# A change to a kernel

A Trainium2 kernel in raw Bass. Each change is traced through the code before it is run; then its result is given, and at the end why.

## The inputs

The reference program's inputs, by name, type and shape:

~~~text
L0_attn_x: float32 [1, 2048, 512]
L0_attn_W_qkv: float32 [512, 1536]
L0_attn_b_qkv: float32 [1536]
L0_attn_W_out: float32 [512, 512]
L0_attn_b_out: float32 [512]
L0_ffn_W1: float32 [2048, 512]
L0_ffn_W2: float32 [512, 2048]
L0_ffn_W3: float32 [2048, 512]
L0_c: float32 [1, 512]
L0_wmod: float32 [512, 3072]
L1_attn_Wq: float32 [512, 512]
L1_attn_bq: float32 [512]
L1_attn_Wk: float32 [512, 512]
L1_attn_bk: float32 [512]
L1_attn_Wv: float32 [512, 512]
L1_attn_bv: float32 [512]
L1_attn_Wo: float32 [512, 512]
L1_attn_bo: float32 [512]
L1_ffn_gate_w: float32 [1408, 512]
L1_ffn_up_w: float32 [1408, 512]
L1_ffn_down_w: float32 [512, 1408]
L1_ffn_gate_s: float32 [1408]
L1_ffn_up_s: float32 [1408]
L1_ffn_down_s: float32 [512]
L1_c: float32 [1, 512]
L1_wmod: float32 [512, 3072]
~~~

## The kernel

This version passes the check below. Parts that the changes do not touch are left out, as marked.

~~~python
from contextlib import ExitStack
import concourse.bass as bass
from concourse import mybir
F32 = mybir.dt.float32
F32R = mybir.dt.float32r
BF16 = mybir.dt.bfloat16
ALU = mybir.AluOpType
ACT = mybir.ActivationFunctionType
AX_X = mybir.AxisListType.X
P = 128
S = 2048
D = 512
HEADS = 16
HD = D // HEADS
G = HEADS // 4
KT = D // P
T = S // P
NB = S // 512
TB = 512 // P
H0 = 2048
# ... lines 21 to 25 left out
BIASROW = 3 * HD
def build_program(nc, a, out):
    with ExitStack() as whole:
# ... lines 29 to 44 left out
        banks = whole.enter_context(nc.psum_tensor("banks", [P, 8, 512], F32))
        bank = [banks[:, i, :] for i in range(8)]
# ... lines 47 to 50 left out
        early = sb(whole, "early_weights", [P, KT * D])
# ... lines 52 to 59 left out
        w2_mixed = dram("w2_mixed", [H0, D])
# ... lines 61 to 70 left out
        class Norm:
# ... lines 72 to 89 left out
            def cols(self, b):
                at = 512 * (b % 2 if self.used else b)
                return slice(at, at + 512)
            def half_stats_vector(self, dve, b, half):
                for t in (2 * half, 2 * half + 1):
                    nc.vector.bn_stats(self.stats[:, t, :], self.src(b, t)).then_inc(self.stats_done, 1)
            def stats_vector(self, dve, b, halves=(0, 1)):
# ... lines 97 to 103 left out
                nc.vector.tensor_scalar(self.ve[:, q, :], self.mv[:, q, :, 1], LN_EPS, None,
                                        ALU.add).then_inc(self.stats_done, 1)
# ... lines 106 to 109 left out
            def z_vector(self, dve, b):
# ... lines 111 to 116 left out
                for t in range(TB):
                    nc.vector.tensor_scalar(self.z[:, b % self.zbufs, t, :], self.src(b, t), self.mv[:, q, t, 0:1],
                                            self.rstd[:, q, t:t + 1], ALU.subtract,
                                            ALU.mult).then_inc(self.z_ready, 1)
            def tensor(self, pe, b):
                pe.wait_ge(self.z_ready, TB * (b + 1))
                for k in range(KT):
# ... lines 124 to 126 left out
                    for t in range(TB):
                        last = nc.tensor.transpose(bank[i % 2][:, t * P:(t + 1) * P],
                                                   self.z[:, b % self.zbufs, t, k * P:(k + 1) * P], ident[:])
                    last.then_inc(self.turned, 1)
            def h_scalar(self, act, b):
                def hi(k):
# ... lines 133 to 136 left out
                    nc.scalar.copy(self.ht[0][:, k, self.cols(b)], self.h[:, i % 2, :]).then_inc(self.hi_ready, 1)
                for k in range(KT):
# ... lines 139 to 142 left out
                    nc.scalar.activation(self.h[:, i % 2, :], bank[i % 2][:], ACT.Identity,
# ... lines 144 to 147 left out
            def split_vector(self, dve, b):
                for k in range(KT):
                    i, cols = KT * b + k, self.cols(b)
                    if k % 2:
                        dve.wait_ge(self.h_ready, i + 1)
                        nc.vector.tensor_copy(self.ht[0][:, k, cols], self.h[:, i % 2, :]).then_inc(self.hi_ready, 1)
                    dve.wait_ge(self.hi_ready, i + 1)
                    nc.vector.tensor_tensor(self.ht[1][:, k, cols], self.h[:, i % 2, :],
                                            self.ht[0][:, k, cols], ALU.subtract).then_inc(self.ht_ready, 1)
        HALF = 6
        def product(dst, lhs, rhs, n, first=True, last=True, before=None, behind=None):
            for i in range(n):
# ... lines 160 to 163 left out
                nc.tensor.matmul(dst, lh, rh, start=(first and i == 0), stop=False)
                nc.tensor.matmul(dst, lh, rl, start=False, stop=False)
                mm = nc.tensor.matmul(dst, ll, rh, start=False, stop=(last and i == n - 1))
                if behind and i < n - 1:
                    behind(i)
            return mm
        with ExitStack() as ctx:
# ... lines 171 to 218 left out
            w_ready = sem(ctx, "w_ready")
# ... lines 220 to 224 left out
            PER = 2 * G + TB
# ... lines 226 to 239 left out
            tokens_b = sb(whole, "tokens_b", [P, T * D], side="right")
            ctx0 = tokens_b[:, :].rearrange("p (g t) -> p g t", g=G)
            QS = 4
            KS = 7
            PS = 4
# ... lines 245 to 247 left out
                    qst.append(sb(amem, f"qst{i}", [P, 4, 512], F32R))
                kst.append(sb(amem, f"kst{i}", [P, 4, 512], F32R))
            probs = sb(amem, "probs", [P, PS, 4, 512])
            pairs_own = sb(amem, "pairs_own", [P, 4, 512])
            pairs = [early_square, pairs_own]
# ... lines 253 to 259 stand in the diff
            q_loaded = [sem(ctx, f"q_loaded{i}") for i in range(QS)]
            max_stored = [sem(ctx, f"max_stored{i}") for i in range(QS)]
            ones_ready = sem(ctx, "ones_ready")
            max_mm = sem(ctx, "max_mm")
            max_read = sem(ctx, "max_read")
# ... lines 265 to 270 left out
            probs_read = sem(ctx, "probs_read")
            pair_ready = sem(ctx, "pair_ready")
            pairs_used = sem(ctx, "pairs_used")
            fin_step = sem(ctx, "fin_step")
            ctx_done = sem(ctx, "ctx_done")
            fw_loaded = sem(ctx, "fw_loaded")
            fw_step = sem(ctx, "fw_step")
            fw_stored = sem(ctx, "fw_stored")
# ... lines 279 to 287 stand in the diff
            slots = []
            for n in range(NQ):
                for i in range(tiles_of(n)):
                    if n and i == TURN_AFTER:
                        slots.append((n - 1, tiles_of(n - 1)))
                    slots.append((n, i))
            slots.append((NQ - 1, tiles_of(NQ - 1)))
            slot_at = {slot: at for at, slot in enumerate(slots)}
            turn_at = [slot_at[(n, tiles_of(n))] for n in range(NQ)]
# ... lines 297 to 301 left out
            QUADS = quads_before(NQ)
            def schedule():
                done, per_quad = PRELUDE, []
                goals = [(quads_before(n) - LEAD, turn_at[n] + 1) for n in range(1, NQ)]
                for q in range(QUADS):
                    free = max(n for n in range(NQ) if n < QS or quads_before(n - QS + 1) + AFTER_LOAD <= q)
                    limit = slot_at[(free + 1, 0)] if free + 1 < NQ else len(slots)
# ... lines 309 to 313 left out
            def max_bank(slot):
                return bank[6 + slot % 2 if slot < PRELUDE else slot % 3]
            max_of_quad = schedule()
            max_quads = 1 + max(q for q in range(QUADS) if len(max_of_quad[q]))
            WIDE_FROM = 4 * (max_quads + (-max_quads) % 3)
            def score_bank(sh):
                return bank[(3, 4, 5, 0, 1, 2)[(sh - WIDE_FROM) % 6] if sh >= WIDE_FROM else 3 + sh % 3]
            quad_of_turn = [next((q for q in range(QUADS) if turn_at[n] in max_of_quad[q]), -1) for n in range(NQ)]
            steps = [(n, i) for n in range(NQ) for i in range(2 * (n % NB + 1))]
# ... lines 323 to 331 stand in the diff
                dst = max_bank(slot)
                if i == 0:
                    pe.wait_ge(q_loaded[n % QS], 48 * (n // QS + 1))
                    pe.wait_ge(k_loaded[n % KS], 48 * (n // KS + 1))
                if slot == 0:
                    pe.wait_ge(mod_copied, len(VECTORS))
                    pe.wait_ge(mod_read, len(VECTORS))
                elif slot == PRELUDE:
# ... lines 340 to 343 left out
                elif slot >= PRELUDE + 3:
                    pe.wait_ge(max_read, slot - 2)
                if i == tiles_of(n):
                    pe.wait_ge(max_chain, n + 1)
                    nc.tensor.transpose(dst[0:4 * TB, 0:P], neg_max[:], ident[:]).then_inc(max_mm, 1)
                    return
                ht, c = divmod(i, j + 1)
                h, t = divmod(ht, TB)
                wide = 512 if c < j else max(P * (t + 1), 2 * P)
                mm = nc.tensor.matmul(dst[:, 0:wide], qst[n % QS][0:BIASROW, h, P * t:P * t + P],
                                      kst[(NB * g + c) % KS][0:BIASROW, h, 0:wide],
                                      start=True, stop=(c < j))
                if c == j:
                    at = P * t
                    mw = 2 * P if t == 0 else P
                    mm = nc.tensor.matmul(dst[:, at:at + mw], ident16[:], mask_queries[:, 0:mw],
                                          start=False, stop=True)
                mm.then_inc(max_mm, 1)
            def max_vector(dve, slot):
                n, i = slots[slot]
                g, j = divmod(n, NB)
                dve.wait_ge(max_mm, slot + 1)
                if i == tiles_of(n):
# ... lines 367 to 371 left out
                    nc.vector.tensor_tensor(max_rows[:, 1, :], turned_max, max_rows[:, 0, :].bitcast(F32),
                                            ALU.subtract).then_inc(max_read, 1)
                    dve.wait_ge(max_read, slot + 1)
                    dve.sem_inc(rows_ready, 1)
                    return
                ht, c = divmod(i, j + 1)
# ... lines 378 to 389 left out
            def qkv_sync(sp):
# ... lines 391 to 397 left out
                def load_x(b):
                    rows = slice(TB * b, TB * b + TB)
# ... lines 400 to 411 left out
                load_x(1)
                sp.dma_start(w_raw[1], tile_rows(a["w_qkv"][1])).then_inc(w_loaded[1], 16)
                sp.dma_start(w_raw[2], tile_rows(a["w_qkv"][2])).then_inc(w_loaded[2], 16)
                load_x(2)
                load_x(3)
# ... lines 417 to 422 stand in the diff
                        pool.wait_ge(norm.z_ready, TB * NB)
                        for i in range(2):
                            nc.gpsimd.memset(kst[i][BIASROW:BIASROW + 2, :, :].bitcast(F32), 1.0).then_inc(ones_ready, 1)
                            pool.wait_ge(ones_ready, i + 1)
                    hi, lo = ((q_hi, q_lo), (k_hi, k_lo))[m // G]
# ... lines 428 to 435 stand in the diff
                pool.wait_ge(gates_stored, 16)
                for i in range(2):
                    pool.wait_ge(qk_stored[i], 32 * NB * G)
            def qkv_tensor(pe):
                def modulate(q):
                    i, second = 2 + q // 2, q % 2
                    (sums if second else products)(i)
                def products(i):
# ... lines 444 to 449 left out
                    for k in range(KT):
                        mm = nc.tensor.matmul(bank[6][32 * k:32 * k + 32, :], cwide[:, l, k, :],
                                              wmod[i % 2][:, k, :], start=True, stop=True)
                    mm.then_inc(mod_mm, 1)
                def sums(i):
# ... lines 455 to 460 left out
                    if vec in (GA, GB):
                        mm = nc.tensor.matmul(bank[7][:], picks[:], mod_parts[:, i % 2, :], start=True, stop=True)
                    else:
                        for k in range(KT):
                            mm = nc.tensor.matmul(bank[7][:, k:k + 1], mod_parts[:, i % 2, P * k:P * k + P],
                                                  picks[:, 0:1], start=True, stop=True)
                    mm.then_inc(mod_sum, 1)
                def item(b, m):
                    cols = norm.cols(b)
# ... lines 470 to 474 left out
                    if b == 0 and m % G == 0 and m:
                        pe.wait_ge(w_ready, KT + m // G)
                    def chunk_ready(k):
                        pe.wait_ge(norm.ht_ready, KT * b + k + 1)
                        if b == 0:
                            pe.wait_ge(w_ready, k + 1)
                    if n >= 4:
                        pe.wait_ge(qkv_out, n - 3)
                    dst = bank[2 + n % 4][:]
                    if m < 2 * G:
                        i, c = m // G, slice(P * (m % G), P * (m % G) + P)
                        mm = product(dst, lambda k: (w_hi[:, i, k, c], w_lo[:, i, k, c]),
                                     lambda k: (ht_hi[:, k, cols], ht_lo[:, k, cols]), KT,
                                     before=chunk_ready if m == 0 else None, behind=maxima)
                    else:
                        at = cols.start + P * (m - 2 * G)
                        c = slice(at, at + P)
                        mm = product(dst, lambda k: (ht_hi[:, k, c], ht_lo[:, k, c]),
                                     lambda k: (w_hi[:, 2, k, :], w_lo[:, 2, k, :]), KT, behind=maxima)
                    mm.then_inc(qkv_done, 1)
# ... lines 495 to 501 left out
            def qkv_scalar(act):
# ... lines 503 to 506 left out
                def copy_parts(i):
# ... lines 508 to 510 left out
                    nc.scalar.copy(mod_parts[:, i % 2, :], bank[6][:]).then_inc(mod_copied, 1)
                def item(b, m):
# ... lines 513 to 520 left out
                    nc.scalar.activation(out_hi[:, e % 2, :], bank[2 + (PER * b + m) % 4][:], ACT.Identity,
# ... lines 522 to 543 left out
            def qkv_vector(dve):
# ... lines 545 to 548 left out
                def take_sum(i):
                    l, vec = VECTORS[i]
                    dve.wait_ge(mod_sum, i + 1)
                    if vec not in (GA, GB):
                        nc.vector.tensor_scalar(mod_cols[:, l, vec, :], bank[7][:, 0:KT],
                                                1.0 if vec in (CA, CB) else 0.0, None,
                                                ALU.add).then_inc(mod_read, 1)
# ... lines 556 to 560 left out
                    nc.vector.tensor_scalar(gate_sign, bank[7][:], 0.0, 2.0, ALU.is_ge, ALU.mult).then_inc(gate_step, 1)
                    nc.vector.tensor_scalar(gate_size[:], bank[7][:], -1.0, 0.25, ALU.mult, ALU.max).then_inc(gate_step, 1)
                    dve.wait_ge(gate_step, done + 2)
                    nc.vector.tensor_tensor(gate_size[:], bank[7][:], gate_size[:], ALU.max).then_inc(gate_step, 1)
                    dve.wait_ge(gate_step, done + 3)
                    nc.vector.scalar_tensor_tensor(out=gate_rows[:, l, int(vec == GB), :], in0=gate_sign,
                                                   scalar=-1.0, in1=gate_size[:], op0=ALU.add,
                                                   op1=ALU.mult).then_inc(gate_step, 1)
                    dve.wait_ge(gate_step, done + 4)
                    dve.sem_inc(mod_read, 1)
                def item(b, m):
# ... lines 572 to 574 left out
                    src = bank[2 + n % 4][:]
                    if m < 2 * G:
# ... lines 577 to 582 left out
                        nc.vector.scalar_tensor_tensor(out=out_lo[:, e % 2, :], in0=src,
                                                       scalar=bias_cols[:, m:m + 1], in1=out_hi[:, e % 2, :],
                                                       op0=ALU.add, op1=ALU.subtract).then_inc(qkv_out, 1)
                        dve.wait_ge(qkv_out, n + 1)
                        dve.sem_inc(qk_lo_ready, 1)
                    else:
# ... lines 589 to 591 left out
                        nc.vector.tensor_tensor(v[:, TB * b + m - 2 * G, :], src, bias_v[:],
                                                ALU.add).then_inc(qkv_out, 1)
# ... lines 594 to 596 left out
                def weights(i):
                    if i == 0:
                        for k in range(KT):
                            dve.wait_ge(w_hi_ready, k + 1)
                            nc.vector.tensor_tensor(w_lo[:, 0, k, :], w_raw[0][:, k, :], w_hi[:, 0, k, :],
                                                    ALU.subtract).then_inc(w_ready, 1)
                        return
                    dve.wait_ge(w_hi_ready, KT + i)
                    nc.vector.tensor_tensor(w_lo[:, i, :, :], w_raw[i], w_hi[:, i, :, :],
                                            ALU.subtract).then_inc(w_ready, 1)
# ... lines 607 to 626 left out
            def attend_sync(sp):
                def load(n):
                    g, j = divmod(n, NB)
                    cols = slice(512 * j, 512 * j + 512)
# ... lines 631 to 634 left out
                    elif n == 2:
                        sp.wait_ge(norm.turned, KT * NB)
                    elif n == 3:
# ... lines 638 to 640 left out
                    elif n == NB:
                        for i in range(2):
                            sp.wait_ge(qk_stored[i], 32 * NB * G)
                    for part, (qs, ks) in enumerate(((q_hi, k_hi), (q_hi, k_lo), (q_lo, k_hi))):
                        rows = slice(HD * part, HD * part + HD)
                        sp.dma_start(qst[n % QS][rows, :, :].bitcast(F32),
                                     qs[g, :, cols].rearrange("(h d) t -> d h t", h=4)).then_inc(q_loaded[n % QS], 16)
                        sp.dma_start(kst[n % KS][rows, :, :].bitcast(F32),
                                     ks[g, :, cols].rearrange("(h d) t -> d h t", h=4)).then_inc(k_loaded[n % KS], 16)
# ... lines 650 to 658 left out
                                 ).then_inc(max_stored[n % QS], 16)
                for n in range(3):
                    load(n)
                rows_of_max(0)
                load(3)
                loads = [(quads_before(n - QS + 1), 1, n) for n in range(QS, NQ)]
# ... lines 665 to 700 stand in the diff
                for i in range(2, KS):
# ... lines 702 to 716 stand in the diff
                def score(s, half, h):
                    n, i = steps[s]
                    g, j = divmod(n, NB)
                    kt = 2 * i + half
                    sh = 4 * (2 * s + half) + h
                    if i == half == h == 0:
                        pe.wait_ge(max_stored[n % QS], 16 * (n // QS + 1))
                        pe.wait_ge(ones_ready, n + 1 if n < 2 else KS + 1)
                    t = kt - TB * j
                    c0 = min(first_column(n, kt), 2 * P)
                    dst = score_bank(sh)
                    if WIDE_FROM + 3 <= sh < WIDE_FROM + 6:
                        pe.wait_ge(max_read, len(slots))
                    elif sh >= WIDE_FROM + 6:
                        pe.wait_ge(exp_done, sh - 5)
                    elif sh >= 3:
# ... lines 733 to 735 left out
                    ck, at = NB * g + kt // TB, P * (kt % TB)
                    mm = nc.tensor.matmul(dst[:, c0:512], kst[ck % KS][0:BIASROW + 2, h, at:at + P],
                                          qst[n % QS][0:BIASROW + 2, h, c0:512], start=True, stop=(t < 0))
                    if t >= 0:
                        mw = 2 * P if t == 3 else P
                        mm = nc.tensor.matmul(dst[:, c0:c0 + mw], ident16[:], mask_keys[:, 2 * P - mw:2 * P],
                                              start=False, stop=True)
                    mm.then_inc(score_mm, 1)
                def phase(s, half):
                    tiles = max_of_quad[2 * s + half]
                    for h in range(4):
                        score(s, half, h)
                        for slot in tiles[len(tiles) * h // 4:len(tiles) * (h + 1) // 4]:
# ... lines 749 to 759 stand in the diff
                    g, j = divmod(n, NB)
                    diagonal = not off_diagonal(s)
                    last = i == 2 * j + 1
                    if i == 0 and n:
                        pe.wait_ge(ctx_done, n)
# ... lines 765 to 770 stand in the diff
                        pe.wait_ge(exp_done, 4 * q + 4)
                        for h in range(4):
                            at = HD * (4 * g + h)
# ... lines 774 to 791 stand in the diff
                        sum_pair(s - 2)
                    if s:
                        context(s - 1)
                    phase(s, 1)
                context(len(steps) - 1)
            def attend_scalar(act):
                for s, (n, i) in enumerate(steps):
                    for half in range(2):
                        q = 2 * s + half
                        c0 = P * max(2 * i + half - TB * (n % NB), 0)
                        for h in range(4):
                            sh = 4 * q + h
# ... lines 804 to 811 stand in the diff
                def final_tile(n):
                    return pairs_own[:, 0, :] if n == NQ - 1 else early_gate[:]
                def finalize(n, part):
                    g, j = divmod(n, NB)
# ... lines 816 to 821 stand in the diff
                        nc.vector.reciprocal(turned_rec[:], tile.rearrange("p (b a) -> p b a", a=32)[:, :, 0]).then_inc(fin_step, 1)
                    elif part == 2:
                        dve.wait_ge(fin_step, 3 * n + 2)
# ... lines 825 to 832 stand in the diff
                    for slot in max_of_quad[2 * s]:
                        max_vector(dve, slot)
                    tiles = max_of_quad[2 * s + 1]
                    for part in range(4):
                        if n and i == 0:
# ... lines 838 to 840 left out
                for part in range(4):
                    finalize(NQ - 1, part)
# ... lines 843 to 865 left out
        def project_out(ctx, tag, there, next_w, bias, src, src_ready, res_ready):
# ... lines 867 to 876 left out
            w_ready = sem(ctx, tag + "w_ready")
# ... lines 878 to 882 left out
            class Parts:
# ... lines 884 to 886 left out
                def next_sync(sp):
                    sp.wait_ge(w_ready, KT)
# ... lines 889 to 894 left out
                def weights_vector(dve):
                    def lo(k):
                        dve.wait_ge(w_hi_s, k + 1)
                        nc.vector.tensor_tensor(w_lo[:, k, :], raw[:, k, :], w_hi[:, k, :], ALU.subtract).then_inc(w_ready, 1)
# ... lines 899 to 906 left out
                def bias_gpsimd(pool):
                    pool.wait_ge(bias_gated, 1)
                    for t in range(T):
                        res_ready(pool, t)
                        nc.gpsimd.tensor_tensor(x[:, t, :], x[:, t, :], bias_row[:], ALU.add).then_inc(xb_ready, 1)
                def half(i):
                    return src[:, :, 2 * P * i:2 * P * i + 2 * P]
                def hi_scalar(act, i):
# ... lines 915 to 917 left out
                    nc.scalar.copy(c_hi[:, i % 2, :, :], Parts.half(i)).then_inc(hi_s, 1)
                def lo_vector(dve, i):
                    dve.wait_ge(hi_s, i + 1)
                    nc.vector.tensor_tensor(c_lo[:, i % 2, :, :], Parts.half(i), c_hi[:, i % 2, :, :],
                                            ALU.subtract).then_inc(c_ready, 1)
                def tensor(pe, i):
                    pe.wait_ge(c_ready, i + 1)
                    for t in range(2):
# ... lines 926 to 928 left out
                        c = slice(P * t, P * t + P)
                        for g in range(G):
                            if n == 0:
                                pe.wait_ge(w_ready, g + 1)
                            mm = product(bank[2 + n % 4][:], lambda _: (c_hi[:, i % 2, g, c], c_lo[:, i % 2, g, c]),
                                         lambda _: (w_hi[:, g, :], w_lo[:, g, :]), 1, first=(g == 0), last=(g == G - 1))
                        mm.then_inc(proj, 1)
                def add_vector(dve, i):
                    for n in (2 * i, 2 * i + 1):
                        dve.wait_ge(proj, n + 1)
                        dve.wait_ge(xb_ready, n + 1)
                        nc.vector.tensor_tensor(x[:, n, :], bank[2 + n % 4][:], x[:, n, :], ALU.add).then_inc(x_ready, 1)
# ... lines 941 to 993 left out
        def feed_forward(tag, layer, there, gate_w, up_w, down_w, hidden, ht, gate_s=None, up_s=None,
# ... lines 995 to 998 left out
            steps = [(s, b) for s in range(len(segs)) for b in range(NB)]
# ... lines 1000 to 1002 left out
            with ExitStack() as ctx:
# ... lines 1004 to 1046 left out
                with nc.Block() as block:
                    @block.sync
                    def _(sp):
# ... lines 1050 to 1071 left out
                        if store is not None:
                            last = len(steps) - NB
                            for b in range(NB):
                                for t in range(TB):
                                    sp.wait_ge(x_added, TB * (last + b) + t + 1)
# ... lines 1077 to 1080 left out
                    def _(pe):
# ... lines 1082 to 1089 left out
                        def up(k):
                            s, b = steps[k]
                            cols = slice(512 * b, 512 * b + 512)
                            for c in range(len(segs[s])):
# ... lines 1094 to 1097 left out
                                for m in range(2):
                                    if s and b == 0 and c == 0:
                                        pe.wait_ge(gu_ready, gu_before(s) + m + 1)
                                    mm = product(bank[2 * (u % 2) + m][:],
# ... lines 1102 to 1104 left out
                                mm.then_inc(up_mm, 1)
# ... lines 1106 to 1177 left out
                    def _(dve):
                        def weights(s):
                            w = len(segs[s]) * P
                            for piece, (m, ks) in enumerate(gu_pieces(s)):
                                dve.wait_ge(gu_hi, gu_before(s) + piece + 1)
                                nc.vector.tensor_tensor(wl[m][:, s % 2, ks, 0:w], raws(s)[m][:, ks, 0:w],
                                                        wh[m][:, s % 2, ks, 0:w], ALU.subtract).then_inc(gu_ready, 1)
                            if mixed:
                                dve.wait_ge(b_hi_s, s + 1)
                                nc.vector.tensor_tensor(dl[:, s % 2, :, :], raw_d, dh[:, s % 2, :, :], ALU.subtract).then_inc(b_ready, 1)
                            else:
                                dve.wait_ge(d_loaded, 16 * (s + 1))
                        def down_weights(s, c):
# ... lines 1191 to 1195 left out
                            src = bank[7][:] if mixed else raw_d[:, c, :]
                            nc.vector.tensor_tensor(down[:, c, :], src, drow, ALU.mult).then_inc(down_s_, 1)
# ... lines 1198 to 1200 left out
                            nc.vector.tensor_tensor(dl[:, s % 2, c, :], down[:, c, :], dh[:, s % 2, c, :],
                                                    ALU.subtract).then_inc(d_ready, 1)
                        def hidden_lo(k, c):
                            u = ubase[k] + c
                            dve.wait_ge(hh_s, u + 1)
                            nc.vector.tensor_tensor(hl[:, k % 2, c, :], act_[:, u % 2, :], hh[:, k % 2, c, :],
                                                    ALU.subtract).then_inc(hl_s, 1)
                        def add_x(k, tiles=range(TB)):
                            s, b = steps[k]
                            for t in tiles:
# ... lines 1211 to 1215 left out
                                nc.vector.tensor_tensor(xt, bank[4 + n % 3][:], xt, ALU.add).then_inc(x_added, 1)
                        weights(0)
                        dve.wait_ge(gate_loaded, 16)
                        if mixed:
                            nc.vector.tensor_scalar(drow, gate, float(H0) ** -0.5, None, ALU.mult).then_inc(drow_ready, 1)
# ... lines 1221 to 1299 left out
        with ExitStack() as ffn:
# ... lines 1301 to 1304 left out
            with ExitStack() as ctx:
# ... lines 1306 to 1324 left out
                w_ready = sem(ctx, "w5_ready")
# ... lines 1326 to 1336 left out
                PER = G + 2 * TB
# ... lines 1338 to 1342 left out
                with nc.Block() as block:
                    @block.sync
                    def _(sp):
# ... lines 1346 to 1353 left out
                        sp.wait_ge(w_ready, KT)
# ... lines 1355 to 1360 left out
                    def _(pool):
                        for k in range(KT):
                            pool.wait_ge(w_hi_ready, k + 1)
                            nc.gpsimd.tensor_tensor(w_lo[:, 0, k, :], w_raw[0][:, k, :], w_hi[:, 0, k, :],
                                                    ALU.subtract).then_inc(w_ready, 1)
                    @block.tensor
                    def _(pe):
                        def kv_step(i):
                            pe.wait_ge(k_ready, i + 1)
                            pe.wait_ge(read5, PER * (i // TB) + G + 2 * (i % TB) + 2)
                            for g in range(G):
                                first = i == 0 and g % 2 == 0
                                mm = nc.tensor.matmul(bank[6 + g // 2][:, (g % 2) * kv_cols:(g % 2 + 1) * kv_cols],
                                                      k_tile[:, i % 2, P * g:P * g + P], v_tile[:, i % 2, g, :],
                                                      start=first, stop=(i == T - 1), skip_group_check=True)
                            mm.then_inc(kv_mm, 1)
                        def item(b, m):
                            cols, n = norm.cols(b), PER * b + m
                            if n >= 4:
                                pe.wait_ge(read5, n - 3)
                            def chunk_ready(k):
                                pe.wait_ge(norm.ht_ready, KT * b + k + 1)
                                if b == 0:
                                    pe.wait_ge(w_ready, k + 1)
                            dst = bank[2 + n % 4][:]
                            if m < G:
                                c = slice(P * m, P * m + P)
                                mm = product(dst, lambda k: (w_hi[:, 0, k, c], w_lo[:, 0, k, c]),
                                             lambda k: (ht_hi[:, k, cols], ht_lo[:, k, cols]), KT,
                                             before=chunk_ready if m == 0 else None)
                            else:
                                i = 1 + (m - G) % 2
                                if b == 0 and m < G + 2:
                                    pe.wait_ge(w_ready, KT + i)
                                at = cols.start + P * ((m - G) // 2)
                                c = slice(at, at + P)
                                mm = product(dst, lambda k: (ht_hi[:, k, c], ht_lo[:, k, c]),
                                             lambda k: (w_hi[:, i, k, :], w_lo[:, i, k, :]), KT)
                            mm.then_inc(proj5, 1)
# ... lines 1400 to 1441 left out
                    def _(dve):
                        def weights(i):
                            dve.wait_ge(w_hi_ready, KT + i)
                            dve.wait_ge(w_ready, KT + i - 1)
                            nc.vector.tensor_tensor(w_lo[:, i, :, :], w_raw[i], w_hi[:, i, :, :],
                                                    ALU.subtract).then_inc(w_ready, 1)
                        def item(b, m):
                            n = PER * b + m
                            if m < G:
# ... lines 1451 to 1453 left out
                                if b == 0 and m == 0:
                                    dve.wait_ge(w_ready, KT + 2)
# ... lines 1456 to 1461 left out
                            if (m - G) % 2 == 0:
                                if i >= 2:
                                    dve.wait_ge(k_ready, i - 1)
                                nc.vector.tensor_tensor(k_biased[:, i % 2, :], bank[2 + n % 4][:], bk[:],
                                                        ALU.add).then_inc(read5, 1)
                            else:
                                if i >= 2:
                                    dve.wait_ge(kv_mm, i - 1)
                                nc.vector.tensor_tensor(v_tile[:, i % 2, :, 0:P],
                                                        bank[2 + n % 4][:].rearrange("p (g e) -> p g e", g=G),
                                                        bv[:].rearrange("p (g e) -> p g e", g=G),
                                                        ALU.add).then_inc(read5, 1)
# ... lines 1474 to 1485 left out
                        for g in range(G):
                            src = bank[6 + g // 2][:, (g % 2) * kv_cols:(g % 2 + 1) * kv_cols]
# ... lines 1488 to 1491 left out
            with ExitStack() as ctx:
# ... lines 1493 to 1496 left out
                at = qt
# ... lines 1498 to 1514 left out
                def zb_step(pe, i):
                    b, g = divmod(i, G)
                    dst = use_bank(pe, ("zb", i))
# ... lines 1518 to 1538 left out
                def in_two_parts(step):
                    def steps(engine, b, part):
# ... lines 1541 to 1545 left out
                with nc.Block() as block:
# ... lines 1547 to 1556 left out
                    def _(pe):
                        for g in range(G):
                            for b in range(NB):
                                last = nc.tensor.matmul(bank[7][32 * b:32 * b + 32, :], k_sum[:, g, :],
# ... lines 1561 to 1668 left out
~~~

## The check

Each version is built for the chip and then run in the instruction-level simulator with its race detector on. The run must end, and the outputs must be finite and agree with the reference within bounds. A version can fail by a data race, a semaphore race, a deadlock, NaN or inf, wrong values, a read of memory that it has not written, or a refusal by the build. The simulator fills memory that was never written with NaN and refuses most reads of bytes that still belong to an earlier tile. The race detector takes semaphore waits and drains, with what follows from them, as order. Queue order serves between TensorE's matmuls and transposes, except in the row-tile case below; on another engine it does not order a compute instruction's write after an earlier compute instruction's read, whatever the distance. It also counts as data races, when nothing orders them, two engines on one PSUM bank and 32-partition quadrant, reads included; two matmuls from different row tiles of one tiling mode into one bank and quadrant; and two Pool instructions in which different Q7 cores both read or both write the same 16 partitions, the cores being counted from each operand's start partition. A wait on an engine's compute instruction covers its earlier compute instructions. Most reads of SBUF or PSUM bytes last written under another tensor's name are refused, padding included.

## Change 1, to the kernel above

~~~diff
--- before.py
+++ after.py
@@ -253,7 +253,7 @@
             ones = sb(amem, "ones", [P, HD])
             turned_rec = sb(amem, "turned_rec", [P, TB * 4])
             FW = 64
-            fw = [tokens_b[:, 6144 + 1024 * i:7168 + 1024 * i].rearrange("p (c d) -> p c d", c=H0 // P)
+            fw = [early[:, FW * (H0 // P) * i:FW * (H0 // P) * (i + 1)].rearrange("p (c d) -> p c d", c=H0 // P)
                   for i in range(2)]
             NQ = G * NB
             k_loaded = [sem(ctx, f"k_loaded{i}") for i in range(KS)]
@@ -279,9 +279,6 @@
             def quads_before(n):
                 g, j = divmod(n, NB)
                 return g * (2 * NB * (NB + 1)) + 2 * j * (j + 1)
-            def off_before(n):
-                g, j = divmod(n, NB)
-                return g * (NB * (NB - 1)) + j * (j - 1)
             def tiles_of(n):
                 return 4 * TB * (n % NB + 1)
             TURN_AFTER = 4
@@ -323,9 +320,13 @@
             def off_diagonal(s):
                 n, i = steps[s]
                 return i < 2 * (n % NB)
-            def off_index(s):
+            pair_index = {}
+            for s, (n, i) in enumerate(steps):
+                if off_diagonal(s) or n % NB or i:
+                    pair_index[s] = len(pair_index)
+            def pair_column(s):
                 n, i = steps[s]
-                return off_before(n) + i
+                return P * max(2 * i + 1 - TB * (n % NB), 0)
             def max_tensor(pe, slot):
                 n, i = slots[slot]
                 g, j = divmod(n, NB)
@@ -417,6 +418,30 @@
                 for i in range(2, len(VECTORS)):
                     load_mod(i)
             def qkv_gpsimd(pool):
+                w2 = a["w2t"].rearrange("(c p) d -> p c d", p=P)
+                w2m = w2_mixed.rearrange("(c p) d -> p c d", p=P)
+                SLICES = D // FW
+                def load_columns(c):
+                    if c == 0:
+                        pool.wait_ge(w_ready, KT + 2)
+                    pool.dma_start(fw[c % 2], w2[:, :, FW * c:FW * c + FW]).then_inc(fw_loaded, 16)
+                def butterfly(c, r, odd):
+                    if r == odd == 0:
+                        pool.wait_ge(fw_loaded, 16 * (c + 1))
+                        if c:
+                            pool.wait_ge(fw_stored, 16 * c)
+                    if odd == 0:
+                        pool.wait_ge(fw_step, 8 * c + 2 * r)
+                    half = 1 << r
+                    src = fw[(c + r) % 2].rearrange("p (a b h) d -> p a b (h d)", b=2, h=half)
+                    dst = fw[(c + r + 1) % 2].rearrange("p (a b h) d -> p a b (h d)", b=2, h=half)
+                    nc.gpsimd.tensor_tensor(dst[:, :, odd, :], src[:, :, 0, :], src[:, :, 1, :],
+                                            ALU.subtract if odd else ALU.add).then_inc(fw_step, 1)
+                def finish_columns(c):
+                    pool.wait_ge(fw_step, 8 * c + 8)
+                    pool.dma_start(w2m[:, :, FW * c:FW * c + FW], fw[c % 2]).then_inc(fw_stored, 16)
+                    if c + 1 < SLICES:
+                        load_columns(c + 1)
                 for e in range(NB * 2 * G):
                     b, m = e // (2 * G), e % (2 * G)
                     if e == 3 * 2 * G:
@@ -428,8 +453,21 @@
                     cols = slice(512 * b, 512 * b + 512)
                     pool.wait_ge(qk_hi_ready, e + 1)
                     pool.dma_start(hi[m % G, :, cols], out_hi[:, e % 2, :].bitcast(F32)).then_inc(qk_stored[e % 2], 16)
+                    c, r = divmod(e - 4, 4)
+                    if c >= 0:
+                        butterfly(c, r, 0)
                     pool.wait_ge(qk_lo_ready, e + 1)
                     pool.dma_start(lo[m % G, :, cols], out_lo[:, e % 2, :].bitcast(F32)).then_inc(qk_stored[e % 2], 16)
+                    if c >= 0:
+                        butterfly(c, r, 1)
+                        if r == 3:
+                            finish_columns(c)
+                    elif r == 3:
+                        load_columns(0)
+                for r in range(4):
+                    butterfly(SLICES - 1, r, 0)
+                    butterfly(SLICES - 1, r, 1)
+                finish_columns(SLICES - 1)
                 pool.wait_ge(gate_step, 4 * 4)
                 pool.dma_start(gates.rearrange("(one r) d -> one r d", one=1),
                                gate_rows[0:1, :, :, :].rearrange("p l g d -> p (l g) d")).then_inc(gates_stored, 16)
@@ -665,36 +703,20 @@
                 turns = [(quad_of_turn[n], 0, n) for n in range(1, NQ)]
                 for _, is_load, n in sorted(loads + turns):
                     (load if is_load else rows_of_max)(n)
-                sp.wait_ge(pairs_used, off_before(NQ))
+                sp.wait_ge(pairs_used, len(pair_index))
                 sp.wait_ge(ctx_done, NQ - 1)
                 load_early_projection(sp, a["w_out0"], 0)
             def attend_gpsimd(pool):
-                w2 = a["w2t"].rearrange("(c p) d -> p c d", p=P)
-                w2m = w2_mixed.rearrange("(c p) d -> p c d", p=P)
-                def load_columns(s):
-                    cols = slice(FW * s, FW * s + FW)
-                    if s:
-                        pool.wait_ge(fw_stored, 16 * s)
-                    pool.dma_start(fw[0], w2[:, :, cols]).then_inc(fw_loaded, 16)
-                def butterflies(s):
-                    cols = slice(FW * s, FW * s + FW)
-                    pool.wait_ge(fw_loaded, 16 * (s + 1))
-                    for r in range(4):
-                        half = 1 << r
-                        src = fw[r % 2].rearrange("p (a b h) d -> p a b (h d)", b=2, h=half)
-                        dst = fw[1 - r % 2].rearrange("p (a b h) d -> p a b (h d)", b=2, h=half)
-                        nc.gpsimd.tensor_tensor(dst[:, :, 0, :], src[:, :, 0, :], src[:, :, 1, :], ALU.add).then_inc(fw_step, 1)
-                        nc.gpsimd.tensor_tensor(dst[:, :, 1, :], src[:, :, 0, :], src[:, :, 1, :], ALU.subtract).then_inc(fw_step, 1)
-                        pool.wait_ge(fw_step, 8 * s + 2 * r + 2)
-                    pool.dma_start(w2m[:, :, cols], fw[0]).then_inc(fw_stored, 16)
                 def add_pair(s):
-                    o = off_index(s)
+                    o, c0 = pair_index[s], pair_column(s)
+                    if o == 0:
+                        pool.wait_ge(fw_stored, 16 * (D // FW))
                     if o >= 2:
                         pool.wait_ge(pairs_used, o - 1)
                     for h in range(4):
                         pool.wait_ge(exp_done, 4 * (2 * s + 1) + h + 1)
-                        nc.gpsimd.tensor_tensor(pairs[o % 2][:, h, :], probs[:, 2 * s % PS, h, :],
-                                                probs[:, (2 * s + 1) % PS, h, :], ALU.add).then_inc(pair_ready, 1)
+                        nc.gpsimd.tensor_tensor(pairs[o % 2][:, h, c0:512], probs[:, 2 * s % PS, h, c0:512],
+                                                probs[:, (2 * s + 1) % PS, h, c0:512], ALU.add).then_inc(pair_ready, 1)
                 pool.wait_ge(qkv_done, PER * NB)
                 pool.wait_ge(qkv_out, PER * NB)
                 nc.gpsimd.memset(ones[:], 1.0).then_inc(ones_ready, 1)
@@ -702,15 +724,8 @@
                     pool.wait_ge(ones_ready, i + 1)
                     nc.gpsimd.memset(kst[i][BIASROW:BIASROW + 2, :, :].bitcast(F32), 1.0).then_inc(ones_ready, 1)
                 pool.wait_ge(ones_ready, KS + 1)
-                mixed_at = {n: s for s, n in enumerate((0, 1, 2, 4, 5, 6, 8, 9))}
-                for s, (n, i) in enumerate(steps):
-                    if i == 0 and n in mixed_at:
-                        load_columns(mixed_at[n])
-                    if off_diagonal(s):
-                        add_pair(s)
-                    elif i == 2 * (n % NB) and n in mixed_at:
-                        butterflies(mixed_at[n])
-                pool.wait_ge(fw_stored, 16 * (D // FW))
+                for s in pair_index:
+                    add_pair(s)
             def attend_tensor(pe):
                 def first_column(n, kt):
                     return P * max(kt - TB * (n % NB), 0)
@@ -749,11 +764,11 @@
                             max_tensor(pe, slot)
                 def sum_pair(s):
                     n, i = steps[s]
-                    o = off_index(s)
+                    o, c0 = pair_index[s], pair_column(s)
                     pe.wait_ge(pair_ready, 4 * (o + 1))
                     for h in range(4):
-                        mm = nc.tensor.matmul(bank[7][HD * h:HD * h + HD, :], ones[:], pairs[o % 2][:, h, :],
-                                              start=(i == 0), stop=False)
+                        mm = nc.tensor.matmul(bank[7][HD * h:HD * h + HD, c0:512], ones[:], pairs[o % 2][:, h, c0:512],
+                                              start=(i == 0), stop=(i == 2 * (n % NB) + 1))
                     mm.then_inc(pairs_used, 1)
                 def context(s):
                     n, i = steps[s]
@@ -765,6 +780,7 @@
                     elif i == 0:
                         pe.wait_ge(max_read, PRELUDE)
                         pe.wait_ge(ones_ready, 3)
+                    paired = s in pair_index
                     for half in range(2):
                         q, kt = 2 * s + half, 2 * i + half
                         c0 = first_column(n, kt)
@@ -774,18 +790,28 @@
                             mm = nc.tensor.matmul(bank[6][HD * h:HD * h + HD, c0:512], v[:, kt, at:at + HD],
                                                   probs[:, q % PS, h, c0:512], start=(kt == 0),
                                                   stop=(last and half == 1))
-                        if not diagonal:
+                        if paired:
+                            if diagonal and half == 0:
+                                mm = narrow_sums(s)
                             mm.then_inc(probs_read, 1)
-                    if not diagonal:
+                    if paired:
+                        if diagonal:
+                            sum_pair(s)
                         return
                     for half in range(2):
                         q, kt = 2 * s + half, 2 * i + half
                         c0 = first_column(n, kt)
                         for h in range(4):
                             mm = nc.tensor.matmul(bank[7][HD * h:HD * h + HD, c0:512], ones[:],
-                                                  probs[:, q % PS, h, c0:512], start=(kt == 0),
-                                                  stop=(last and half == 1))
+                                                  probs[:, q % PS, h, c0:512], start=(kt == 0), stop=False)
                         mm.then_inc(probs_read, 1)
+                def narrow_sums(s):
+                    n, i = steps[s]
+                    at = first_column(n, 2 * i)
+                    for h in range(4):
+                        mm = nc.tensor.matmul(bank[7][HD * h:HD * h + HD, at:at + P], ones[:],
+                                              probs[:, 2 * s % PS, h, at:at + P], start=False, stop=False)
+                    return mm
                 for s, (n, i) in enumerate(steps):
                     phase(s, 0)
                     if s >= 2 and off_diagonal(s - 2):
@@ -804,8 +830,8 @@
                             act.wait_ge(score_mm, sh + 1)
                             if q >= PS and h == 0:
                                 act.wait_ge(probs_read, q - PS + 1)
-                            if q >= PS and off_diagonal(s - 2):
-                                act.wait_ge(pair_ready, 4 * off_index(s - 2) + h + 1)
+                            if s - 2 in pair_index:
+                                act.wait_ge(pair_ready, 4 * pair_index[s - 2] + h + 1)
                             nc.scalar.activation(probs[:, q % PS, h, c0:512], score_bank(sh)[:, c0:512],
                                                  ACT.Exp, scale=SCALE).then_inc(exp_done, 1)
             def attend_vector(dve):
@@ -816,6 +842,7 @@
                     tile = final_tile(n)
                     if part == 0:
                         dve.wait_ge(probs_read, quads_before(n + 1))
+                        dve.wait_ge(pairs_used, pair_index[steps.index((n, 2 * j + 1))] + 1)
                         nc.vector.transpose(tile, bank[7][:]).then_inc(fin_step, 1)
                     elif part == 1:
                         dve.wait_ge(fin_step, 3 * n + 1)
@@ -825,8 +852,6 @@
                         nc.vector.transpose(tile, turned_rec[:].unsqueeze(2).broadcast_to([P, 4 * TB, 32])).then_inc(fin_step, 1)
                     else:
                         dve.wait_ge(fin_step, 3 * n + 3)
-                        if n == 3 * NB:
-                            dve.wait_ge(fw_stored, 16 * (D // FW))
                         nc.vector.tensor_tensor(ctx0[:, g, 512 * j:512 * j + 512], bank[6][:], tile,
                                                 ALU.mult).then_inc(ctx_done, 1)
                 for s, (n, i) in enumerate(steps):
~~~

### Trace

1. Hunks in the diff's order.
   - `fw` moves from `tokens_b` columns 6144 to 8191 to two halves of `early` ([P, 2048] fp32).
   - `off_before` and `off_index` go; `pair_index` and `pair_column` come.
   - `qkv_gpsimd` gains `load_columns`, `butterfly`, `finish_columns`, using `fw_loaded`, `fw_step`, `fw_stored`, `w2_mixed`.
   - `attend_sync` waits for `pairs_used` at `len(pair_index)`.
   - `attend_gpsimd` loses the butterflies; `add_pair` takes a column start and a wait on `fw_stored`.
   - PE: `sum_pair` narrowed with a new stop flag; `context` gains `paired`; `narrow_sums` is new; banks 6 and 7.
   - ACT: a `pair_ready` wait for more steps. DVE: a new `pairs_used` wait in part 0; the `fw_stored` wait at `n == 3 * NB` goes.

2. Sizes of `fw`. `FW * (H0 // P)` is 64 * 16 = 1024, so `fw[0]` is columns 0 to 1023 and `fw[1]` 1024 to 2047. KT * D = 2048, an exact fit. No space is added. The Pool operands are SBUF fp32 starting at partition 0, as Pool may use.

3. Slice schedule in `qkv_gpsimd`. There are 32 trips. e = 0 gives `divmod(-4, 4)` = (-1, 0); e = 3 gives (-1, 3) and calls `load_columns(0)`. e = 4 to 7 run slice 0, e = 28 to 31 run slice 6, whose `finish_columns(6)` loads slice 7. The tail runs slice 7, for which `c + 1 < SLICES` is false. Eight loads, eight stores, 64 steps: `fw_stored` ends at 128.

4. Are the butterflies ordered? Slice c, round r reads `fw[(c + r) % 2]` and writes the other. Round 0 waits for `fw_loaded` at 16(c+1); each add waits for `fw_step` at 8c + 2r, which is every earlier add and subtract. The Trainium skill's GPSIMD page warns that consecutive Pool instructions are no barrier; here each round carries a semaphore wait. The subtract has no wait of its own, but it only reads the same source and writes the other half of the destination.
   Round 3 writes `fw[(c + 4) % 2]` = `fw[c % 2]`, which `finish_columns` stores after step 8c + 8. This closes in order.

5. Could the next load or round overwrite live bytes? Load c+1 targets `fw[(c + 1) % 2]`, read last by round 3 of slice c, complete at step 8c + 8. The store of slice c-1 read the same half; slice c waited for `fw_stored` at 16c before its first round. Round 0 of slice c+1 writes `fw[c % 2]`, still being stored, but waits for `fw_stored` at 16(c+1) first. One load and one store at most are in flight per semaphore, which meets the DMA page's warning about two DMAs sharing one. No semaphore race.

6. What held `early` before? Its earlier use is in lines left out. `load_columns(0)` waits for `w_ready` at KT + 2, incremented by the vector subtractions that read `w_raw[0..2]` after `w_hi_ready`; if `early` is one of the raw weight tiles, both readers are covered.

7. Can that wait deadlock? Pool stands at e = 3 after issuing both stores of e = 3. `out_hi` and `out_lo` have two slots, so items 4 and 5 can be written from the stores of e = 2 and 3; item 6 needs Pool again. `weights(2)` must therefore come on DVE before item 6. PE needs `KT + 1` at m = 4 and `KT + 2` at m = 8 only. The place of `weights(2)` is left out, so this stays open as a possibility without evidence for it.

8. `fw` against `pairs[0]` (`early_square`). If that is a view of `early`, the first `add_pair`, o = 0, waits for `fw_stored` at 128 before writing. That covers all stores, and steps up to 64 were waited for earlier. Later pairs follow on Pool. The block's former final wait on `fw_stored` is replaced by this one. `tokens_b` is no longer touched by `fw`, so the DVE wait at `n == 3 * NB` has nothing left to guard.

9. Pair indices. Only steps with j = 0, i = 0 are missing. Each g has 2 + 4 + 6 + 8 = 20 steps, so 19 pairs, 76 in all. s = 1 has o = 0. Last: s = 79, o = 75.
   `pair_column` is 0 off the diagonal, 128 at i = 2j, 384 at i = 2j + 1: the first column of half 1. Half 0 starts at 0 or 256, so the pair lacks exactly P columns, 0:128 or 256:384, and `narrow_sums` adds `at:at + P` there. Coverage is complete and nothing counts twice. Every column Pool reads was written by exp, since half 0 starts no higher than `c0`, and `exp_done` at 4(2s+1)+h+1 covers both halves.

10. Accumulation in bank 7. For j = 0, step i = 0 starts with kt = 0 over 0:512; then i = 1 adds narrow 256:384 and the pair 384:512. For j = 1, with s0 the first step of n, the pair of i = 0 starts over 0:512 at iteration s0 + 2; that of i = 1 comes at s0 + 3, before `context(s0 + 2)` with the narrow sums of i = 2. So the start precedes every other write.
   Does one head's start clear another's bits? Each head writes 32 partitions, its own quadrant, and the Trainium skill's PSUM page clears bits per bank and written quadrants. The stop falls on columns 384:512, the same place as before, and the page says `last_mm` has no effect.

11. Order of `pairs_used`. At iteration s, off-diagonal `sum_pair(s - 2)` runs before `context(s - 1)`, which may sum s - 1. Across a tile end, i = 2j + 1 is summed at the next tile's first iteration, and that tile's i = 0 two iterations later. The order equals index order, so `add_pair`'s wait at o - 1 means pair o - 2 has been read.

12. Does the new PE wait in `context` close a cycle? `context(s - 1)` waits for pair s - 1. Pool needs exps of step s - 1, already awaited by PE, and the use of the pair two indices back, summed at iteration s - 1 or earlier (or earlier in s). The exp of step s - 1 needs `probs_read` up to step s - 3 and pair s - 3, whose own Pool wait concerns a pair summed by iteration s - 2 or so. Every dependency points back. DVE is not in that chain.

13. Reuse of `probs`. Exp of step s overwrites the slots of step s - 2. It waits `probs_read` at q - 3, where each half's increment now follows its context and narrow matmuls; and, for `s - 2 in pair_index`, `pair_ready` at 4o + h + 1 per head, covering Pool's reads. For unpaired steps the increment sits on the bank 7 matmul. Negative s - 2 is absent from the dictionary. The total stays two per step, matching `quads_before`.

14. `finalize` reads bank 7. `probs_read` now fires before the last `sum_pair`, so is the transpose exposed to a collision? The added wait `pairs_used` at index + 1 covers that matmul. The next writes to bank 7 come after `pe.wait_ge(ctx_done, n)` at the next tile's i = 0. DVE blocks there only on PE work placed before `phase(s, 1)`, like the `probs_read` wait beside it.
   For n = 15 the tile is `pairs_own[:, 0, :]`, and pair 75 lies in `pairs_own`; the wait at 76 puts its read and, through `pair_ready`, its write first.

15. `load_early_projection` waits for `pairs_used` 76 and `ctx_done` 15, so the last `pairs[0]` use, o = 74, is over. No other printed line names `off_index` or `off_before`.

16. Weighing. The riskiest new access is DVE's transpose of bank 7 after the delayed diagonal pair sum, closed by `dve.wait_ge(pairs_used, ...)`; beside it, `fw` in `early` under `pairs[0]` is closed by the wait for 128 at o = 0. The residue is the unseen place of `weights(2)` and the unseen owner of `early` before e = 3. The forecast is a pass.

Verdict before the run: it passes the check (chance of passing: 83 in 100).

### Result

The version passed the check. It also gave the right result on a Trainium2 chip.

## Why change 1 passed

A near version failed with a data race:

~~~text
PsumBankConflict: PSUM bank conflict (core 0): DVE READ(banks) and the earlier PE WRITE(banks) both use PSUM bank 7, partitions 0-31, and nothing orders them: the earlier instruction is PE instruction #923 and engine DVE is only synchronized with PE instructions through #922.
Prior Instruction I-2445 :  PE Matmult wait:S[pair_ready]>=4 out=[dt.float32@banks_set+3968:[[4096, 32], [1, 128]]] in=[dt.float32@early_weights_set+384:[[2048, 128], [1, 128]], dt.float32@ones_set:[[32, 128], [1, 32]]] start_tensor_calc=False stop_tensor_calc=True tile_size=(128, 32) tile_position=(0, 0) 
[cut]
~~~

From that version to this one (the hunks that bear on the fault; one other is left out):

~~~diff
--- before.py
+++ after.py
@@ -790,20 +791,26 @@
                                                   probs[:, q % PS, h, c0:512], start=(kt == 0),
                                                   stop=(last and half == 1))
-                        if not diagonal:
+                        if paired:
+                            if diagonal and half == 0:
+                                mm = narrow_sums(s)
                             mm.then_inc(probs_read, 1)
-                    if not diagonal:
+                    if paired:
+                        if diagonal:
+                            sum_pair(s)
                         return
-                    paired = s in pair_index
-                    for half in range(1 if paired else 2):
+                    for half in range(2):
                         q, kt = 2 * s + half, 2 * i + half
                         c0 = first_column(n, kt)
-                        c1 = c0 + P if paired else 512
                         for h in range(4):
-                            mm = nc.tensor.matmul(bank[7][HD * h:HD * h + HD, c0:c1], ones[:],
-                                                  probs[:, q % PS, h, c0:c1], start=(kt == 0), stop=False)
+                            mm = nc.tensor.matmul(bank[7][HD * h:HD * h + HD, c0:512], ones[:],
+                                                  probs[:, q % PS, h, c0:512], start=(kt == 0), stop=False)
                         mm.then_inc(probs_read, 1)
-                    if paired:
-                        sum_pair(s)
-                        pe.sem_inc(probs_read, 1)
+                def narrow_sums(s):
+                    n, i = steps[s]
+                    at = first_column(n, 2 * i)
+                    for h in range(4):
+                        mm = nc.tensor.matmul(bank[7][HD * h:HD * h + HD, at:at + P], ones[:],
+                                              probs[:, 2 * s % PS, h, at:at + P], start=False, stop=False)
+                    return mm
                 for s, (n, i) in enumerate(steps):
                     phase(s, 0)
@@ -836,4 +843,5 @@
                     if part == 0:
                         dve.wait_ge(probs_read, quads_before(n + 1))
+                        dve.wait_ge(pairs_used, pair_index[steps.index((n, 2 * j + 1))] + 1)
                         nc.vector.transpose(tile, bank[7][:]).then_inc(fin_step, 1)
                     elif part == 1:
~~~

The weakest place is DVE's read of bank 7 after a diagonal tile's last pair sum. In `context`, the last `mm.then_inc(probs_read, 1)` now precedes `sum_pair(s)`, so `dve.wait_ge(probs_read, quads_before(n + 1))` cannot cover those matmuls. The added `dve.wait_ge(pairs_used, pair_index[steps.index((n, 2 * j + 1))] + 1)` does: `sum_pair` ends with `mm.then_inc(pairs_used, 1)` on its last matmul, and that wait covers its earlier ones.

The near version lacked that wait and closed with `sum_pair(s)` then `pe.sem_inc(probs_read, 1)`. Its message names PE #923: bank 7 (3968 = 7 * 512 + 384), 128 columns, `pair_ready` at 4, source `early_weights_set+384`. That is the first `sum_pair` matmul of s = 1, o = 0. DVE was ordered only through #922, likely the last narrow matmul, which carried a `then_inc`; the reader is likely `nc.vector.transpose(tile, bank[7][:])`, which the message does not name. The count of 4 for n = 0 was completed by a bare increment. The Trainium skill's PSUM page states the rule: a sequencer-only increment waits for dispatch, not completion. The message agrees.

The `fw` halves lie under `pairs[0]`, as the same operand shows; the wait for `fw_stored` at `16 * (D // FW)` = 128 at o = 0 guards them.

The trace in hindsight. Step 14 decided it: it asked whether the transpose is exposed because `probs_read` fires before the last `sum_pair`, and closed that with the `pairs_used` wait; the near run shows exactly that fault. Recounted: 8 slices, 64 steps, `fw_stored` 128; 20 steps and 19 pairs per group, 76 in all; the last index 75 gives the wait at 76.

Step 7 left open where `weights(2)` stands on DVE, which rests on left-out lines; the pass settles that it does not deadlock. Step 6 rested on the left-out owner of `early`; the check found no race there. Step 8's "if" is settled by the message: `pairs[0]` starts at the base of `early_weights_set`.

To carry over. When a sum is moved behind the matmul whose semaphore announced a PSUM bank as finished, check that the bank's reader waits on an increment that covers the new last matmul, such as one attached to it or to a later matmul, not on a bare increment queued after it with no covering wait or drain between.
